# A change to a kernel

A Trainium2 kernel in raw Bass. Each change is traced through the code before it is run; then its result is given, and at the end why.

## The inputs

From the reference program:

~~~python
kernel_name = 'mk_adj_preln_d2_adj_64_abb032'
_drawn_inputs = setup_inputs
def setup_inputs(seed: int = 0):
    np.random.seed(seed)
    _w = jnp.asarray
    def _rec_inputs():
        import jax
        import jax.numpy as jnp
        _gk = jax.random.key(seed)
        x = -0.006082 + 1.001 * jax.random.normal(jax.random.fold_in(_gk, 1), (8192, 64), jnp.float32)
        _a = jax.random.bernoulli(jax.random.fold_in(_gk, 2), 0.000976562, (8192, 8192))
        _a = jnp.logical_or(_a, jnp.swapaxes(_a, -1, -2))
        _a = jnp.logical_or(_a, jnp.eye(8192, dtype=bool))
        adj = _a.astype(jnp.int32)
        return x, adj
    x, adj = _rec_inputs()
    def _L0_gnn_setup():
        import jax, jax.numpy as jnp
        import numpy as np
        ALPHA = 0.2
        NEG_INF = -9000000000000000.0
        key = jax.random.key(seed)
        k1, k2, k3, k4 = jax.random.split(key, 4)
        N, F_IN, F_OUT = (1024, 64, 64)
        h = jax.random.normal(k1, (N, F_IN), dtype=jnp.float32)
        adj = jax.random.randint(k2, (N, N), 0, 2, dtype=jnp.int32)
        lim_W = 1.414 * np.sqrt(6.0 / (F_IN + F_OUT))
        W = jax.random.uniform(k3, (F_IN, F_OUT), minval=-lim_W, maxval=lim_W, dtype=jnp.float32)
        lim_a = 1.414 * np.sqrt(6.0 / (2 * F_OUT + 1))
        a = jax.random.uniform(k4, (2 * F_OUT, 1), minval=-lim_a, maxval=lim_a, dtype=jnp.float32)
        return {'h': h, 'adj': adj, 'W': W, 'a': a}
    _L0_gnn_all = _L0_gnn_setup()
    _L0_gnn_in = {k: v for k, v in _L0_gnn_all.items() if k in ('W', 'a', )}
    del _L0_gnn_all
    def _L1_gnn_setup():
        import jax, jax.numpy as jnp
        import numpy as np
        N = 8192
        F_IN = 64
        F_OUT = 64
        ALPHA = 0.2
        NEG_INF = -9000000000000000.0
        key = jax.random.key(seed)
        k1, k2, k3, k4 = jax.random.split(key, 4)
        h = jax.random.normal(k1, (N, F_IN), dtype=jnp.float32)
        adj = jax.random.randint(k2, (N, N), 0, 2, dtype=jnp.int32)
        W = jax.random.normal(k3, (F_OUT, F_IN), dtype=jnp.float32) * (1.0 / np.sqrt(F_IN))
        a = jax.random.normal(k4, (2 * F_OUT,), dtype=jnp.float32) * (1.0 / np.sqrt(2 * F_OUT))
        return {'h': h, 'adj': adj, 'W': W, 'a': a}
    _L1_gnn_all = _L1_gnn_setup()
    _L1_gnn_in = {k: v for k, v in _L1_gnn_all.items() if k in ('W', 'a', )}
    del _L1_gnn_all
    return {
        "x": x,
        "adj": adj,
        "L0_gnn_W": _L0_gnn_in["W"],
        "L0_gnn_a": _L0_gnn_in["a"],
        "L1_gnn_W": _L1_gnn_in["W"],
        "L1_gnn_a": _L1_gnn_in["a"],
    }
def setup_inputs(seed=0):
    import zlib
    import numpy as np
    out = dict(_drawn_inputs(seed))
    spreads = {}
    factors = {}
    for name, (base, spread) in spreads.items():
        noise = np.random.default_rng([zlib.crc32(name.encode()), seed]).standard_normal(out[name].shape)
        drawn = base * np.exp(spread * noise) if base else spread * noise
        out[name] = jnp.asarray(drawn.astype(out[name].dtype))
    for name, factor in factors.items():
        out[name] = (out[name] * factor).astype(out[name].dtype)
    return out
~~~

## The kernel

This version passes the check below. Parts that the changes do not touch are left out, as marked.

~~~python
from contextlib import ExitStack
import numpy as np
import concourse.bass as bass
from concourse import mybir
ALU = mybir.AluOpType
ACT = mybir.ActivationFunctionType
AX = mybir.AxisListType
F32 = mybir.dt.float32
BF16 = mybir.dt.bfloat16
FP16 = mybir.dt.float16
FP8 = mybir.dt.float8e4
I32 = mybir.dt.int32
U16 = mybir.dt.uint16
U8 = mybir.dt.uint8
P = 128
LEAK = 0.2
EPS = 1e-5
BITS = 16
MARK = 0x40
MARKS = 0x4040
STEEP = 1e20
SPREAD = 12.0
TALL = 16.0
SEED = 2.0 ** -80
FAR = 1e30
def gat2_kernel(nc, x, adj, w0, a0, w1, a1, out):
    N, F = x.shape
    TILES = N // P
    GT = 4
    GROUP = GT * P
    GROUPS = N // GROUP
    GTS = (4, 8)
    LGROUPS = tuple(TILES // gt for gt in GTS)
    CTS = (8, 4)
    CHUNKS = tuple(TILES // ct for ct in CTS)
    UTS = (32, 16)
    UNPACKED = 2
    CPU = 4
    BLOCK = CTS[0] * GTS[0] * P
    LAYER = (0, LGROUPS[0] * CHUNKS[0])
    WPT = P // BITS
    LW = 1024
    LT = LW // P
    STEPS = N // LW
    GSTEPS = GT * STEPS
    PACE = GSTEPS // CHUNKS[0]
    AHEAD = 6 * PACE
    NAT = 8
    STAGES = 8
    OWN_BANKS = 2
    H = F + 1
    PARTS = 2
    PIECE = PARTS * H
    COLS = (0, PIECE, 2 * PIECE, 3 * PIECE)
    TOP = 2.0 ** 14
    QT = TILES // 4
    QB = QT // GT
    SB = 8
    SPLITS = TILES // SB
    TOG = 4
    EARLY = 3
    SPANS = (((0, 4),), ((0, EARLY), (EARLY, 4)))
    TURN = (0, 4)
    PROJ = (2, 6)
    ALL = 2 * GSTEPS
    FINISH = 6
# ... lines 67 to 69 left out
    def steps_at(c, limit):
        return [s for s in range(AHEAD + c * PACE, AHEAD + (c + 1) * PACE) if s < limit]
    def words_at(c, limit):
        done = [s + 1 for s in range(AHEAD + (c - 2) * PACE, AHEAD + (c - 1) * PACE) if (s + 1) % STEPS == 0]
        return [d // STEPS - 1 for d in done if d <= limit]
    def own_tiles(L, g, c):
        if L == 1:
            return int(c % 4 != 3 and not (isinstance(g, int) and g == 0 and c < 4))
        return int(c % 2 == 1 or (isinstance(g, int) and g >= GROUPS - 2))
# ... lines 79 to 91 left out
    def chunk(L, g, c):
        return g * CHUNKS[L] + (LAYER[L] + c)
    def where(L, r, e, side):
        if L == 0:
            return r, e
        q = 2 * r + e
        early = q < 3 * OWN_BANKS
        return q // 3 + (6 if early and side else 0), q % 3
    def last_in_bank(L, r, side):
        bank = where(L, r, 1, side)[0]
        return max(k for k in range(GTS[L]) if bank in (where(L, k, 0, side)[0], where(L, k, 1, side)[0]))
    with ExitStack() as ctx:
        def sb(name, shape, dt):
            return ctx.enter_context(nc.sbuf_tensor(name, shape, dt))
        def sem(name):
            return ctx.enter_context(nc.semaphore(name))
        x1 = nc.dram_tensor("x1_scratch", (N, F), F32)
        s_dram = nc.dram_tensor("s_scratch", (2, N), F32)
        d_dram = nc.dram_tensor("d_scratch", (2, N), F32)
        y_general = nc.dram_tensor("y_general", (2, N, F), F32)
        psum = ctx.enter_context(nc.psum_tensor("psum", [P, 8, 512], F32))
# ... lines 113 to 149 left out
        uv = sb("uv", [P, 2, TILES], F32)
# ... lines 151 to 163 left out
        def later(width):
            at[0] += width
            assert at[0] <= (STAGES + NAT) * LW // 2
            return stage_f[:, at[0] - width:at[0]]
# ... lines 168 to 172 left out
        sums_of = (sums0, sums1)
        total_of = (total0, total1)
        x_tiles = (x_tile0, x_tile1)
        y_tiles = (y_tile0, y_tile1)
        hneg_of = (hneg0, hneg1)
        th_of = (th0, th1)
        ex_of = (ex0, ex1)
        tmp_of = (tmp0, tmp1)
        rden_of = (rden0, rden1)
# ... lines 182 to 199 left out
        LC = 8
        vlow = toggle[:, :].bitcast(F32).rearrange("p (c j) -> p c j", j=LW)
        vhigh = work_f[:, TILES * F:2 * TILES * F].rearrange("p (c j) -> p c j", j=LW)
        scores = [vlow[:, c, :] if c < LC // 2 else vhigh[:, c - LC // 2, :] for c in range(LC)]
        nat = natural.rearrange("p s w -> p (s w)").bitcast(U8)
        adj_chunk = nat[:, 0:4 * LW].bitcast(I32)
        masked_d = nat[:, 0:4 * LW].bitcast(F32)
        d_row = nat[:, 4 * LW:8 * LW].bitcast(F32)
        leaked = d_row
# ... lines 209 to 211 left out
        chunk_max = small[:, 2 * P:2 * P + LC]
        chunk_sum = small[:, 2 * P + LC:2 * P + 2 * LC]
        col = [small[:, 3 * P + k:3 * P + k + 1] for k in range(6)]
        s_cur, row_max, row_leak, minus_max, row_sum, row_inv = col
# ... lines 216 to 256 left out
        chunk_used = sem("chunk_used")
        unpacked = sem("unpacked")
        anded = sem("anded")
        masks_ready = sem("masks_ready")
        bank_done = sem("bank_done")
        bank_free = sem("bank_free")
        sums_free = sem("sums_free")
        neg_ready = sem("neg_ready")
        tanh_ready = sem("tanh_ready")
        finish_step = sem("finish_step")
        y_ready = sem("y_ready")
        xt_in = sem("xt_in")
        y_stored = sem("y_stored")
        def pair(name):
            return [sem(f"{name}_{l}") for l in range(2)]
        unsafe_ready = sem("unsafe_ready")
        gen_d_turn = pair("gen_d_turn")
        gen_d_copied = pair("gen_d_copied")
        gen_d_stored = pair("gen_d_stored")
        gen_x_in = pair("gen_x_in")
        gen_in = pair("gen_in")
        gen_masked = pair("gen_masked")
        gen_scores = pair("gen_scores")
        gen_probs = pair("gen_probs")
        gen_turned = pair("gen_turned")
        gen_lhs = pair("gen_lhs")
        gen_mm = pair("gen_mm")
        gen_neg = pair("gen_neg")
        gen_tanh = pair("gen_tanh")
        gen_y = pair("gen_y")
        gen_y_stored = pair("gen_y_stored")
        gen_fixed = pair("gen_fixed")
        gen_step = pair("gen_step")
        def when_unsafe(eng, L, body):
            eng.wait_ge(unsafe_ready, L + 1)
            flag_value = eng.value_load(unsafe[0:1, L:L + 1], min_val=0, max_val=2)
            with eng.If(flag_value > 0):
                body()
        def settled(eng):
            eng.sem_inc(apart, 1)
        adj_t = adj.rearrange("(r p) (l w) -> r p l w", p=P, w=LW)
        block = ctx.enter_context(nc.Block())
        src_of = [x, x1[:, :]]
        dst_of = [x1[:, :], out]
        @block.sync
        def _(sp):
# ... lines 303 to 307 left out
            def load_x(L, q0, q1):
                src = src_of[L].rearrange("(t p) f -> p t f", p=P)
                for q in range(q0, q1):
                    sp.dma_start(xall[L][:, q * QT:(q + 1) * QT, :], src[:, q * QT:(q + 1) * QT, :]).then_inc(x_in[q], 16)
            def store_s(L):
                sp.wait_ge(s_copied, L + 1)
                sp.dma_start(s_dram[L].rearrange("(t p) -> t p", p=P), s_turned).then_inc(s_stored, 16)
                sp.wait_ge(s_stored, 16 * (L + 1))
            def move(L, g):
                gg = g + L * LGROUPS[0]
                gt = GTS[L]
                src = src_of[L].rearrange("(t p) f -> p t f", p=P)
                dst = dst_of[L].rearrange("(t p) f -> p t f", p=P)
                if not (isinstance(g, int) and gg == 0):
                    sp.wait_ge(finish_step, gg * FINISH)
                settled(sp)
                sp.dma_start(x_tiles[L][:, :, :], src[:, bass.ds(g * gt, gt), :]).then_inc(xt_in, 16)
                sp.wait_ge(y_ready, gg + 1)
                settled(sp)
                sp.dma_start(dst[:, bass.ds(g * gt, gt), :], y_tiles[L][:, :, :]).then_inc(y_stored, 16)
                sp.wait_ge(y_stored, (gg + 1) * 16)
                settled(sp)
            def load_row(L, g):
                gg = g + L * LGROUPS[0]
                rows = GTS[L] * P
                if not (isinstance(g, int) and g + L == 0):
                    sp.wait_ge(row_in, gg * 16)
                into = s_rows[L]
                sp.dma_start(into[:, g % 2, :] if isinstance(g, int) else into[:, bass.ds(g % 2, 1), :].rearrange("p o i -> p (o i)"),
                             s_dram[L:L + 1, bass.ds(g * rows, rows)].to_broadcast((P, rows))).then_inc(row_in, 16)
            def general(L):
                sp.wait_ge(gen_d_copied[L], 1)
                sp.dma_start(d_dram[L].rearrange("(t p) -> t p", p=P), d_turned).then_inc(gen_d_stored[L], 16)
                sp.wait_ge(gen_d_stored[L], 16)
                with sp.Fori(0, TILES) as r:
                    sp.dma_start(x_gen, src_of[L].rearrange("(t p) f -> t p f", p=P)[bass.ds(r, 1)]
                                 .rearrange("t p f -> (t p) f")).then_inc(gen_x_in[L], 16)
                    for c in range(LC):
                        sp.wait_ge(gen_masked[L], r * LC + (c + 1))
                        settled(sp)
                        sp.dma_start(adj_chunk, adj_t[bass.ds(r, 1), :, c, :].rearrange("r p w -> (r p) w")
                                     ).then_inc(gen_in[L], 16)
                        sp.dma_start(d_row, d_dram[L:L + 1, c * LW:(c + 1) * LW].to_broadcast((P, LW))
                                     ).then_inc(gen_in[L], 16)
                    sp.wait_ge(gen_y[L], r + 1)
                    settled(sp)
                    sp.dma_start(y_general[L].rearrange("(t p) f -> t p f", p=P)[bass.ds(r, 1)]
                                 .rearrange("t p f -> (t p) f"), y_gen).then_inc(gen_y_stored[L], 16)
                    sp.wait_ge(gen_y_stored[L], (r + 1) * 16)
                    settled(sp)
            def replace(L, q0, q1, nth):
                rows = slice(q0 * QT * P, q1 * QT * P)
                sp.dma_start(dst_of[L][rows, :], y_general[L][rows, :]).then_inc(gen_fixed[L], 16)
                sp.wait_ge(gen_fixed[L], 16 * nth)
            load_x(0, 0, 4)
# ... lines 363 to 368 left out
            with sp.Fori(2, GROUPS) as g:
                sp.wait_ge(masks_ready, (g - 1) * CHUNKS[0])
                settled(sp)
                load_row(0, g)
# ... lines 373 to 378 left out
            when_unsafe(sp, 0, lambda: replace(0, EARLY, 4, 2))
            load_x(1, EARLY, 4)
            store_s(1)
            when_unsafe(sp, 1, lambda: general(1))
            load_row(1, 0)
            load_row(1, 1)
            with sp.Fori(2, LGROUPS[1]) as g:
                sp.wait_ge(masks_ready, (g - 1) * CHUNKS[1] + LAYER[1])
                settled(sp)
                load_row(1, g)
                move(1, g - 2)
            move(1, LGROUPS[1] - 2)
            move(1, LGROUPS[1] - 1)
            when_unsafe(sp, 1, lambda: replace(1, 0, 4, 1))
        @block.scalar
        def _(act):
            act.sem_inc(stored, 2)
            act.sem_inc(bank_free, GT)
            def store_words(g, k):
                r = g * GT + k
                act.wait_ge(packed, (r + 1) * STEPS + NAT)
                settled(act)
                nc.scalar.copy(words[:, :, bass.ds(r * WPT, WPT)],
                               psum[:, 4 + k % 2, 0:TILES * WPT].rearrange("p (t w) -> p t w", t=TILES)
                               ).then_inc(stored, 1)
            def square_of(L, q):
                act.wait_ge(centred, 4 * L + q + 1)
                if L == 1 and q >= 2:
                    act.wait_ge(var_sums, 4 * L + q - 1)
                nc.scalar.activation(square[L][q], xall[L][:, q * QT:(q + 1) * QT, :], ACT.Square
                                     ).then_inc(squared, 1)
            def root(L, span):
                q0, q1 = SPANS[L][span]
                t = slice(q0 * QT, q1 * QT)
                act.wait_ge(var_ready, L + span + 1)
                nc.scalar.activation(std[:, t], var[:, t], ACT.Sqrt).then_inc(std_ready, 1)
            def rectify(L, b0, b1):
                for b in range(b0, b1):
                    act.wait_ge(turned, L * GROUPS + b + 1)
                    nc.scalar.activation(ht[:, b % 2, :], psum[:, TURN[L] + b % 2, 0:2 * P], ACT.Relu
                                         ).then_inc(ht_ready, 1)
                    if L == 0 and b % 8 == 7:
                        store_words(0, b // 8)
            def prepare(L):
                act.wait_ge(s_turn, L + 1)
                nc.scalar.copy(s_turned, psum[0:TILES, TURN[L], 0:P]).then_inc(s_copied, 1)
                act.wait_ge(exp_in, L + 1)
                nc.scalar.activation(dg[:, 0, :], sd[:, :, 1], ACT.Exp, bias=shift[:, 0:1])
                nc.scalar.activation(dg[:, 1, :], sd[:, :, 1], ACT.Exp, bias=shift[:, 1:2], scale=LEAK)
                nc.scalar.activation(uv[:, 0, :], zc[:, 2, :], ACT.Exp)
                nc.scalar.activation(uv[:, 1, :], zc[:, 3, :], ACT.Exp).then_inc(exp_ready, 1)
                when_unsafe(act, L, lambda: general(L))
                def round_off(i):
                    for k in range(2):
                        for e in range(2):
                            act.wait_ge(scaled[e], i * 2 + (L * SPLITS + k + 1))
                            settled(act)
                            nc.scalar.copy(parts[e][:, bass.ds((i * 2 + k) * SB, SB), 0, 0:F],
                                           rest[:, e, k, :, :]).then_inc(hi_ready[e], 1)
# ... lines 438 to 446 left out
            def general(L):
                act.wait_ge(gen_d_turn[L], 1)
                nc.scalar.copy(d_turned, psum[0:TILES, TURN[L] + 1, 0:P]).then_inc(gen_d_copied[L], 1)
                with act.Fori(0, TILES) as r:
                    for c in range(LC):
                        act.wait_ge(gen_scores[L], r * LC + (c + 1))
                        settled(act)
                        nc.scalar.activation(scores[c], scores[c], ACT.Exp, bias=minus_max).then_inc(gen_probs[L], 1)
                    for c in range(LC):
                        act.wait_ge(gen_turned[L], r * LC + (c + 1))
                        act.wait_ge(gen_mm[L], r * LC + (c + 1))
                        settled(act)
                        nc.scalar.copy(probs_t, psum[:, 0:2, :].rearrange("p b (t i) -> p (b t) i", i=P)
                                       ).then_inc(gen_lhs[L], 1)
                    act.wait_ge(gen_neg[L], r + 1)
                    settled(act)
                    nc.scalar.activation(th0[:, 0, :], hneg0[:, 0, :], ACT.Tanh, scale=0.5).then_inc(gen_tanh[L], 1)
                act.wait_ge(gen_y[L], TILES)
# ... lines 465 to 475 left out
            def take_sums(L, g, side):
                gt = GTS[L]
                act.wait_ge(sums_free, g + (L * LGROUPS[0] + 1))
                for r in range(gt):
                    last = last_in_bank(L, r, side)
                    if last < gt - 1:
                        act.wait_ge(bank_done, g * (gt - 1) + (L * LGROUPS[0] * (GTS[0] - 1) + last + 1))
                    else:
                        act.wait_ge(chunk_used, chunk(L, g, CHUNKS[L] - 1) + (TOG + 1))
                    settled(act)
                    for e in range(2):
                        bank, third = where(L, r, e, side)
                        ins = nc.scalar.activation(sums_of[L][:, r, PARTS * e:PARTS * (e + 1), :].rearrange("p k h -> p (k h)"),
                                                   psum[:, bank, COLS[third]:COLS[third + 1]], ACT.Copy,
                                                   scale=uv[:, e, bass.ds(g * GTS[L] + r, 1)])
                    ins.then_inc(bank_free, 1)
            def tanh(L, g):
                act.wait_ge(neg_ready, g + (L * LGROUPS[0] + 1))
                settled(act)
                nc.scalar.activation(th_of[L][:, :, :], hneg_of[L][:, :, :], ACT.Tanh, scale=0.5)
                nc.scalar.activation(ex_of[L][:, :, :], hneg_of[L][:, :, :], ACT.Exp).then_inc(tanh_ready, 1)
            def group(L, g, limit, first, side=0):
                act.wait_ge(row_in, (g + (L * LGROUPS[0] + 1)) * 16)
                for c in range(CHUNKS[L]):
                    signs(L, g, c)
                    if L == 0:
                        for k in words_at(c, limit):
                            store_words(g + 1, k)
                    if not first:
                        if L == 0 and c == 1:
                            take_sums(0, g - 1, 0)
                        if L == 0 and c == 5:
                            tanh(0, g - 1)
                        if L == 1 and c == 2:
                            take_sums(1, g - 1, 1 - side)
                        if L == 1 and c == 13:
                            tanh(1, g - 1)
# ... lines 513 to 528 left out
            root(1, 0)
            rectify(1, 0, (EARLY - 1) * QB)
            square_of(1, EARLY)
            rectify(1, (EARLY - 1) * QB, EARLY * QB)
            root(1, 1)
            rectify(1, EARLY * QB, GROUPS)
            prepare(1)
            group(1, 0, 0, True)
            with act.Fori(0, LGROUPS[1] // 2 - 1) as h:
                group(1, h * 2 + 1, 0, False, 1)
                group(1, h * 2 + 2, 0, False, 0)
            group(1, LGROUPS[1] - 1, 0, False, 1)
            take_sums(1, LGROUPS[1] - 1, 1)
            tanh(1, LGROUPS[1] - 1)
        @block.gpsimd
        def _(pool):
            nc.gpsimd.memset(ident[:, :], 0.0).then_inc(const_pool, 1)
            pool.wait_ge(const_pool, 1)
            nc.gpsimd.affine_select(out=ident[:, :], in_=ident[:, :], compare_op=ALU.not_equal, fill=1.0, base=0,
                                    pattern=[[-1, P]], channel_multiplier=1).then_inc(const_pool, 1)
            def load_adj(row_tile, first_step, steps=range(STEPS)):
                for s in steps:
                    slot = s % STAGES
                    pool.wait_ge(conv, first_step + (s + 1))
                    pool.dma_start(stage[:, slot, :], adj_t[bass.ds(row_tile, 1), :, s, :].rearrange("r p w -> (r p) w")
                                 ).then_inc(stage_in[slot], 16)
            def reduce_tops(L):
                pool.wait_ge(dmax_part, L + 1)
                nc.gpsimd.partition_all_reduce(top[:, :], tops[:, :], P,
                                               bass.bass_isa.ReduceOp.max).then_inc(dmax_ready, 1)
            pool.wait_ge(x_in[2], 16)
            for r in range(GT - 1):
                load_adj(r, r * STEPS)
            load_adj(GT - 1, (GT - 1) * STEPS, range(0, STEPS // 2))
            reduce_tops(0)
            load_adj(GT - 1, (GT - 1) * STEPS, range(STEPS // 2, STEPS))
            with pool.Fori(GT, TILES) as r:
                load_adj(r, r * STEPS)
            reduce_tops(1)
        @block.vector
        def _(dve):
# ... lines 570 to 575 left out
            def link(ins):
                links[0] += 1
                ins.then_inc(chain, 1)
                dve.wait_ge(chain, links[0])
# ... lines 580 to 602 left out
            def convert(eights, s):
                dve.wait_ge(stage_in[s % STAGES], (eights + (s // STAGES + 1)) * 16)
                dve.wait_ge(packed, eights * 8 + (s + 1))
                nc.vector.tensor_scalar(natural[:, s % NAT, :], stage[:, s % STAGES, :], 0.0, None,
                                        ALU.is_gt).then_inc(conv, 1)
            def centre(L, q):
                t = slice(q * QT, (q + 1) * QT)
                dve.wait_ge(x_in[q], 16 * (L + 1))
                link(nc.vector.tensor_reduce(mean[:, t], xall[L][:, t, :], AX.X, ALU.add))
                link(nc.vector.tensor_scalar(mean[:, t], mean[:, t], -1.0 / F, None, ALU.mult))
                nc.vector.tensor_tensor(xall[L][:, t, :], xall[L][:, t, :],
                                        mean[:, t].unsqueeze(2).to_broadcast((P, QT, F)),
                                        ALU.add).then_inc(centred, 1)
            def spread_of(L, q):
                t = slice(q * QT, (q + 1) * QT)
                dve.wait_ge(squared, 4 * L + q + 1)
                nc.vector.tensor_reduce(var[:, t], square[L][q], AX.X, ALU.add).then_inc(var_sums, 1)
            def variance(L, span):
                q0, q1 = SPANS[L][span]
                t = slice(q0 * QT, q1 * QT)
                dve.wait_ge(var_sums, 4 * L + q1)
                nc.vector.tensor_scalar(var[:, t], var[:, t], 1.0 / F, EPS, ALU.mult, ALU.add).then_inc(var_ready, 1)
            def invert_std(L, span):
                q0, q1 = SPANS[L][span]
                t = slice(q0 * QT, q1 * QT)
                dve.wait_ge(std_ready, L + span + 1)
                link(nc.vector.reciprocal(rstd[:, t], std[:, t]))
                link(nc.vector.tensor_tensor(newton[:, t], rstd[:, t], rstd[:, t], ALU.mult))
                link(nc.vector.tensor_tensor(newton[:, t], newton[:, t], var[:, t], ALU.mult))
                link(nc.vector.tensor_scalar(newton[:, t], newton[:, t], -0.5, 1.5, ALU.mult, ALU.add))
                link(nc.vector.tensor_tensor(rstd[:, t], rstd[:, t], newton[:, t], ALU.mult))
# ... lines 634 to 710 left out
            def plant(L, n):
                if n == 0:
                    dve.wait_ge(whmean_mm, L + 1)
                    nc.vector.tensor_reduce(seed[:, 0:F], psum[:, PROJ[L] + 1, 0:8 * F].rearrange("p (t f) -> p f t", t=8),
                                            AX.X, ALU.add).then_inc(seed_step, 1)
                else:
                    dve.wait_ge(seed_step, L * 8 + n)
                if n == 1:
                    nc.vector.tensor_scalar(seed[:, 0:F], seed[:, 0:F], SEED / N, None, ALU.mult).then_inc(seed_step, 1)
                if n in (2, 4, 6):
                    nc.vector.tensor_copy(seed_part[:, :], seed[:, :]).then_inc(seed_step, 1)
                if n == 3:
                    nc.vector.tensor_scalar(seed_sum[:, :], seed_part[:, :], ident[:, 0:1], None, ALU.mult)
                if n in (5, 7):
                    ins = nc.vector.scalar_tensor_tensor(seed_sum[:, :], seed_part[:, :], ident[:, n // 2 - 1:n // 2],
                                                         seed_sum[:, :], ALU.mult, ALU.add)
                    if n == 7:
                        ins.then_inc(seed_step, 1)
                if n in (3, 5):
                    nc.vector.tensor_tensor(seed[:, :], seed[:, :], seed_part[:, :], ALU.subtract).then_inc(seed_step, 1)
                if n == 8:
                    for k in range(3):
                        ins = nc.vector.tensor_copy(seed_w[:, COLS[k]:COLS[k] + H], seed_sum[:, :])
                    ins.then_inc(seed_ready, 1)
                    nc.vector.memset(seed[:, F:H], SEED)
            GEN_STEPS = 5 * LC + 6 + 3 * LC + 3 + 7
            def general(L):
                dve.sem_inc(gen_masked[L], 1)
                with dve.Fori(0, TILES) as r:
                    done = [0]
                    def link(ins):
                        done[0] += 1
                        ins.then_inc(gen_step[L], 1)
                        dve.wait_ge(gen_step[L], r * GEN_STEPS + done[0])
                    for c in range(LC):
                        dve.wait_ge(gen_in[L], r * (LC * 32) + (c + 1) * 32)
                        link(nc.vector.tensor_scalar(scores[c], adj_chunk, 0, None, ALU.is_gt))
                        link(nc.vector.tensor_tensor(masked_d, scores[c], d_row, ALU.mult))
                        link(nc.vector.tensor_scalar(scores[c], scores[c], FAR, -FAR, ALU.mult, ALU.add))
                        link(nc.vector.tensor_tensor(scores[c], scores[c], masked_d, ALU.add))
                        dve.sem_inc(gen_masked[L], 1)
                        link(nc.vector.tensor_reduce(chunk_max[:, c:c + 1], scores[c], AX.X, ALU.max))
                    link(nc.vector.tensor_copy(s_cur, sd[:, bass.ds(r, 1), 0]))
                    link(nc.vector.tensor_reduce(row_max, chunk_max, AX.X, ALU.max))
                    link(nc.vector.tensor_tensor(row_max, row_max, s_cur, ALU.add))
                    link(nc.vector.tensor_scalar(row_leak, row_max, LEAK, None, ALU.mult))
                    link(nc.vector.tensor_tensor(row_max, row_max, row_leak, ALU.max))
                    link(nc.vector.tensor_scalar(minus_max, row_max, -1.0, None, ALU.mult))
                    for c in range(LC):
                        link(nc.vector.tensor_scalar(scores[c], scores[c], s_cur, None, ALU.add))
                        link(nc.vector.tensor_scalar(leaked, scores[c], LEAK, None, ALU.mult))
                        link(nc.vector.tensor_tensor(scores[c], scores[c], leaked, ALU.max))
                        dve.sem_inc(gen_scores[L], 1)
                    for c in range(LC):
                        dve.wait_ge(gen_probs[L], r * LC + (c + 1))
                        ins = nc.vector.tensor_reduce(chunk_sum[:, c:c + 1], scores[c], AX.X, ALU.add)
                    link(ins)
                    link(nc.vector.tensor_reduce(row_sum, chunk_sum, AX.X, ALU.add))
                    link(nc.vector.reciprocal(row_inv, row_sum))
                    dve.wait_ge(gen_mm[L], (r + 1) * LC + 1)
                    link(nc.vector.tensor_scalar(y_gen, psum[:, 2, 0:F], row_inv, None, ALU.mult))
                    nc.vector.tensor_scalar(hneg0[:, 0, :], y_gen, 0.0, None, ALU.min).then_inc(gen_neg[L], 1)
                    dve.wait_ge(gen_tanh[L], r + 1)
                    link(nc.vector.tensor_scalar(hneg0[:, 0, :], th0[:, 0, :], -0.5, 0.5, ALU.mult, ALU.add))
                    link(nc.vector.reciprocal(hneg0[:, 0, :], hneg0[:, 0, :]))
                    link(nc.vector.tensor_tensor(hneg0[:, 0, :], hneg0[:, 0, :], th0[:, 0, :], ALU.mult))
                    link(nc.vector.tensor_scalar(y_gen, y_gen, 0.0, None, ALU.max))
                    link(nc.vector.tensor_tensor(y_gen, y_gen, hneg0[:, 0, :], ALU.add))
                    dve.wait_ge(gen_x_in[L], (r + 1) * 16)
                    link(nc.vector.tensor_tensor(y_gen, y_gen, x_gen, ALU.add))
                    dve.sem_inc(gen_y[L], 1)
                    assert done[0] == GEN_STEPS, done[0]
            def unpack(L, g, u):
                n = chunk(L, g, (u - 1) * CPU)
                if not (isinstance(g, int) and n <= 0):
                    dve.wait_ge(chunk_used, n + TOG)
                gt, ut = GTS[L], UTS[L]
                half = CPU * BLOCK
# ... lines 789 to 798 left out
            def own_signs(L, g, c):
                dve.wait_ge(chunk_used, chunk(L, g, c) + 1)
                dve.wait_ge(row_in, (g + (L * LGROUPS[0] + 1)) * 16)
                row = (s_rows[L][:, g % 2, :] if isinstance(g, int)
                       else s_rows[L][:, bass.ds(g % 2, 1), :].rearrange("p o i -> p (o i)"))
# ... lines 804 to 808 left out
            def masks(L, g, c, between):
# ... lines 810 to 819 left out
                if c % CPU == 0:
                    dve.wait_ge(unpacked, g * (CHUNKS[L] // CPU) + ((LAYER[L] + c) // CPU + 1))
                nc.vector.tensor_tensor(pos, edge, pos, ALU.bitwise_and).then_inc(anded, 1)
                between(1)
# ... lines 824 to 827 left out
                between(2)
            def finish(L, g, step):
                gg = g + L * LGROUPS[0]
                gt = GTS[L]
                before = gg * FINISH
                parts4, sum1, inv, h, hn = sums_of[L], total_of[L], rden_of[L], tmp_of[L], hneg_of[L]
                if step == 0:
                    dve.wait_ge(bank_free, g * gt + (L * TILES + gt + GT))
                    nc.vector.tensor_tensor(parts4[:, :, 0:2, :], parts4[:, :, 0:2, :], parts4[:, :, 2:4, :],
                                            ALU.add).then_inc(finish_step, 1)
                if step == 1:
                    dve.wait_ge(finish_step, before + 1)
                    nc.vector.tensor_tensor(sum1[:, :, :], parts4[:, :, 0, :], parts4[:, :, 1, :],
                                            ALU.add).then_inc(finish_step, 1)
                if step == 2:
                    dve.wait_ge(finish_step, before + 2)
                    dve.sem_inc(sums_free, 1)
                    nc.vector.reciprocal(inv[:, :, :], sum1[:, :, F:H]).then_inc(finish_step, 1)
                if step == 3:
                    dve.wait_ge(finish_step, before + 3)
                    nc.vector.tensor_tensor(h[:, :, :], sum1[:, :, 0:F], inv[:, :, :].to_broadcast((P, gt, F)),
                                            ALU.mult).then_inc(finish_step, 1)
                if step == 4:
                    dve.wait_ge(finish_step, before + 4)
                    nc.vector.tensor_scalar(hn[:, :, :], h[:, :, :], 0.0, None, ALU.min).then_inc(neg_ready, 1)
                if step == 5:
                    dve.wait_ge(tanh_ready, gg + 1)
                    nc.vector.scalar_tensor_tensor(hn[:, :, :], ex_of[L][:, :, :], 1.0, th_of[L][:, :, :], ALU.add,
                                                   ALU.mult).then_inc(finish_step, 1)
                if step == 6:
                    dve.wait_ge(xt_in, (gg + 1) * 16)
                    nc.vector.scalar_tensor_tensor(h[:, :, :], h[:, :, :], 0.0, x_tiles[L][:, :, :], ALU.max,
                                                   ALU.add).then_inc(finish_step, 1)
                if step == 7:
                    dve.wait_ge(finish_step, before + FINISH)
                    if not (isinstance(g, int) and gg == 0):
                        dve.wait_ge(y_stored, gg * 16)
                    nc.vector.tensor_tensor(y_tiles[L][:, :, :], hn[:, :, :], h[:, :, :], ALU.add).then_inc(y_ready, 1)
            def finish_between(L, g, c, k):
                if L == 0:
                    if c == 3:
                        finish(0, g, k)
                    if c == 4 and k < 2:
                        finish(0, g, 3 + k)
                    if c == 6 and k > 0:
                        finish(0, g, 4 + k)
                    if c == 7 and k == 0:
                        finish(0, g, 7)
                elif k == 1:
                    if 5 <= c < 10:
                        finish(1, g, c - 5)
                    if c == 11:
                        finish(1, g, 6)
                    if c == 14:
                        finish(1, g, 5)
                    if c == 15:
                        finish(1, g, 7)
            def group(L, g, limit, first):
                if L == 0:
                    dve.wait_ge(stored, g * GT + (GT + 2))
                for c in range(CHUNKS[L]):
                    if c % CPU == 0:
                        unpack(L, g, c // CPU)
                    def between(k):
                        if L == 0:
                            for s in steps_at(c, limit)[(0, 1, 2)[k]:(1, 2, PACE)[k]]:
                                convert((g + 1) * (GSTEPS // 8), s)
                        if not first:
                            finish_between(L, g - 1, c, k)
                    masks(L, g, c, between)
# ... lines 898 to 929 left out
            for i in range(EARLY - 1):
                take_wh(1, i)
            centre(1, EARLY)
            take_wh(1, EARLY - 1)
            spread_of(1, EARLY)
            variance(1, 1)
            invert_std(1, 1)
            take_wh(1, EARLY)
            prepare(1)
            group(1, 0, 0, True)
            with dve.Fori(1, LGROUPS[1]) as g:
                group(1, g, 0, False)
            for step in (0, 1, 2, 3, 4, 6, 5, 7):
                finish(1, LGROUPS[1] - 1, step)
        @block.tensor
        def _(pe):
            pe.sem_inc(packed, NAT)
            pe.sem_inc(chunk_used, TOG)
            def constants():
                pe.wait_ge(const_in, 96)
                pe.wait_ge(const_pool, 2)
                for l in range(2):
                    ins = nc.tensor.transpose(psum[0:F, 0, l * F:(l + 1) * F], wrow[:, l, :], ident[0:F, 0:F])
                ins.then_inc(const_pe, 1)
                pe.wait_ge(const_dve, 3)
                nc.tensor.matmul(psum[0:F, 1, 0:2], wcol[:, 0, :], acol[:, 0, :], start=True, stop=True)
# ... lines 956 to 959 left out
            def pack(g, s):
                step = g * GSTEPS + s
                k = s // STEPS
                pe.wait_ge(conv, step + (STAGES + 1))
                if s % STEPS == 0:
                    pe.wait_ge(stored, g * GT + k + 1)
# ... lines 966 to 973 left out
                def turn(b):
                    if b % QB == 0:
                        pe.wait_ge(centred, 4 * L + b // QB + 1)
                    for j in range(GT // 2):
                        t = b * GT + 2 * j
                        ins = nc.tensor.transpose(psum[:, TURN[L] + b % 2, j * P:(j + 1) * P],
                                                  xall[L][:, t:t + 2, :].rearrange("p t f -> p (t f)"), ident[:, :])
                    ins.then_inc(turned, 1)
                def project(b):
                    pe.wait_ge(ht_ready, L * GROUPS + b + 1)
                    pe.wait_ge(wh_free, L * GROUPS + b + 1)
                    for j in range(GT // 2):
                        ins = nc.tensor.matmul(psum[:, PROJ[L] + b % 2, j * 2 * (F + 2):(j + 1) * 2 * (F + 2)],
                                               ht[:, b % 2, j * P:(j + 1) * P],
                                               waug[:, L, :, :].rearrange("p k f -> p (k f)"),
                                               start=True, stop=True)
                    ins.then_inc(wh_mm, 1)
# ... lines 991 to 1018 left out
            def general(L):
                nc.tensor.transpose(psum[0:TILES, TURN[L] + 1, 0:P], sd[:, :, 1], ident[:, :]).then_inc(gen_d_turn[L], 1)
                pe.sem_inc(gen_mm[L], 1)
                with pe.Fori(0, TILES) as r:
                    for c in range(LC):
                        pe.wait_ge(gen_probs[L], r * LC + (c + 1))
                        settled(pe)
                        for k in range(LT):
                            ins = nc.tensor.transpose(psum[:, k // 4, (k % 4) * P:(k % 4 + 1) * P],
                                                      scores[c][:, k * P:(k + 1) * P], ident[:, :])
                        ins.then_inc(gen_turned[L], 1)
                        pe.wait_ge(gen_lhs[L], r * LC + (c + 1))
                        settled(pe)
                        for k in range(LT):
                            t = c * LT + k
                            ins = nc.tensor.matmul(psum[:, 2, 0:F], probs_t[:, k, :], wh[:, t, :],
                                                   start=t == 0, stop=t == TILES - 1)
                        ins.then_inc(gen_mm[L], 1)
# ... lines 1037 to 1050 left out
            def group(L, g, limit, side=0):
                for c in range(CHUNKS[L]):
                    n = chunk(L, g, c)
                    if L == 0:
                        for s in steps_at(c, limit)[:2]:
                            pack(g + 1, s)
                    pe.wait_ge(masks_ready, n + 1)
                    settled(pe)
                    for r in range(GTS[L]):
                        if c == 0:
                            seed_bank(L, g, r, side)
                        for j in range(CTS[L]):
                            t = c * CTS[L] + j
                            for e, mask in ((0, tog[L][:, c % TOG, j, r * P:(r + 1) * P]),
                                            (1, bits[L][:, (c // CPU) % UNPACKED, (c % CPU) * CTS[L] + j, r * P:(r + 1) * P])):
                                bank, third = where(L, r, e, side)
                                ins = nc.tensor.matmul(psum[:, bank, COLS[third]:COLS[third + 1]], mask.bitcast(FP8),
                                                       parts[e][:, t, :, :].rearrange("p k h -> p (k h)"),
                                                       start=False, stop=(c == CHUNKS[L] - 1 and j == CTS[L] - 1),
                                                       skip_group_check=True)
                        if c == CHUNKS[L] - 1 and r < GTS[L] - 1:
                            ins.then_inc(bank_done, 1)
                    ins.then_inc(chunk_used, 1)
                    if L == 0:
                        for s in steps_at(c, limit)[2:]:
                            pack(g + 1, s)
# ... lines 1077 to 1093 left out
_INS = ["x", "adj", "L0_gnn_W", "L0_gnn_a", "L1_gnn_W", "L1_gnn_a"]
def kernel(**inputs):
# ... lines 1096 to 1100 left out
    for name in _INS:
        a = np.ascontiguousarray(inputs[name])
        arrays[f"in_{name}_dram"] = a
        args.append(nc.dram_tensor(f"in_{name}_dram", a.shape, _mybir.dt.from_np(a.dtype), kind="ExternalInput").ap())
    args.append(nc.dram_tensor("out_dram", inputs["x"].shape, _mybir.dt.float32, kind="ExternalOutput").ap())
# ... lines 1106 to 1109 left out
~~~

## The check

Each version is built for the chip and then run in the instruction-level simulator with its race detector on. The run must end, and the outputs must be finite and agree with the reference within bounds. A version can fail by a data race, a semaphore race, a deadlock, NaN or inf, wrong values, a read of memory that it has not written, or a refusal by the build. The simulator fills memory that was never written with NaN and refuses most reads of bytes that still belong to an earlier tile. The race detector takes semaphore waits and drains, with what follows from them, as order. Queue order serves between TensorE's matmuls and transposes, except in the row-tile case below; on another engine it does not order a compute instruction's write after an earlier compute instruction's read, whatever the distance. It also counts as data races, when nothing orders them, two engines on one PSUM bank and 32-partition quadrant, reads included; two matmuls from different row tiles of one tiling mode into one bank and quadrant; and two Pool instructions in which different Q7 cores both read or both write the same 16 partitions, the cores being counted from each operand's start partition. A wait on an engine's compute instruction covers its earlier compute instructions. Most reads of SBUF or PSUM bytes last written under another tensor's name are refused, padding included.

## Change 1, to the kernel above

~~~diff
--- before.py
+++ after.py
@@ -267,6 +267,12 @@
         y_ready = sem("y_ready")
         xt_in = sem("xt_in")
         y_stored = sem("y_stored")
+        tail_act = sem("tail_act")
+        tail_dve = sem("tail_dve")
+        tail_step = sem("tail_step")
+        tail_neg = sem("tail_neg")
+        tail_tanh = sem("tail_tanh")
+        tail_y = sem("tail_y")
         def pair(name):
             return [sem(f"{name}_{l}") for l in range(2)]
         unsafe_ready = sem("unsafe_ready")
@@ -287,6 +293,14 @@
         gen_y_stored = pair("gen_y_stored")
         gen_fixed = pair("gen_fixed")
         gen_step = pair("gen_step")
+        LAST = LGROUPS[1] - 1
+        TAIL = GTS[1] // 2
+        def tail_row_done(eng, r):
+            last = last_in_bank(1, r, 1)
+            if last < GTS[1] - 1:
+                eng.wait_ge(bank_done, LAST * (GTS[1] - 1) + (LGROUPS[0] * (GTS[0] - 1) + last + 1))
+            else:
+                eng.wait_ge(chunk_used, chunk(1, LAST, CHUNKS[1] - 1) + (TOG + 1))
         def when_unsafe(eng, L, body):
             eng.wait_ge(unsafe_ready, L + 1)
             flag_value = eng.value_load(unsafe[0:1, L:L + 1], min_val=0, max_val=2)
@@ -388,7 +402,15 @@
                 load_row(1, g)
                 move(1, g - 2)
             move(1, LGROUPS[1] - 2)
-            move(1, LGROUPS[1] - 1)
+            sp.wait_ge(finish_step, (LGROUPS[0] + LAST) * FINISH)
+            sp.dma_start(x_tiles[1][:, :, :], src_of[1].rearrange("(t p) f -> p t f", p=P)[:, LAST * GTS[1]:TILES, :]
+                         ).then_inc(xt_in, 16)
+            for h in range(2):
+                t0 = LAST * GTS[1] + h * TAIL
+                sp.wait_ge(tail_y, h + 1)
+                sp.dma_start(dst_of[1].rearrange("(t p) f -> p t f", p=P)[:, t0:t0 + TAIL, :],
+                             y_tiles[1][:, h * TAIL:(h + 1) * TAIL, :]).then_inc(y_stored, 16)
+            sp.wait_ge(y_stored, (LGROUPS[0] + LAST + 2) * 16)
             when_unsafe(sp, 1, lambda: replace(1, 0, 4, 1))
         @block.scalar
         def _(act):
@@ -538,8 +560,18 @@
                 group(1, h * 2 + 1, 0, False, 1)
                 group(1, h * 2 + 2, 0, False, 0)
             group(1, LGROUPS[1] - 1, 0, False, 1)
-            take_sums(1, LGROUPS[1] - 1, 1)
-            tanh(1, LGROUPS[1] - 1)
+            act.wait_ge(sums_free, LAST + (LGROUPS[0] + 1))
+            for r in range(GTS[1]):
+                tail_row_done(act, r)
+                bank, third = where(1, r, 0, 1)
+                nc.scalar.activation(sums_of[1][:, r, 0:PARTS, :].rearrange("p k h -> p (k h)"),
+                                     psum[:, bank, COLS[third]:COLS[third + 1]], ACT.Copy,
+                                     scale=uv[:, 0, LAST * GTS[1] + r:LAST * GTS[1] + r + 1]).then_inc(tail_act, 1)
+            for h in range(2):
+                rows = slice(h * TAIL, (h + 1) * TAIL)
+                act.wait_ge(tail_neg, h + 1)
+                nc.scalar.activation(th_of[1][:, rows, :], hneg_of[1][:, rows, :], ACT.Tanh, scale=0.5)
+                nc.scalar.activation(ex_of[1][:, rows, :], hneg_of[1][:, rows, :], ACT.Exp).then_inc(tail_tanh, 1)
         @block.gpsimd
         def _(pool):
             nc.gpsimd.memset(ident[:, :], 0.0).then_inc(const_pool, 1)
@@ -733,38 +765,53 @@
                         ins = nc.vector.tensor_copy(seed_w[:, COLS[k]:COLS[k] + H], seed_sum[:, :])
                     ins.then_inc(seed_ready, 1)
                     nc.vector.memset(seed[:, F:H], SEED)
-            GEN_STEPS = 5 * LC + 6 + 3 * LC + 3 + 7
+            GEN_STEPS = 5 * LC + 6 + 3 * LC + LC + 2 + 7
+            HALF = LC // 2
             def general(L):
                 dve.sem_inc(gen_masked[L], 1)
                 with dve.Fori(0, TILES) as r:
                     done = [0]
-                    def link(ins):
+                    def link(ins, rolled=0):
                         done[0] += 1
                         ins.then_inc(gen_step[L], 1)
-                        dve.wait_ge(gen_step[L], r * GEN_STEPS + done[0])
-                    for c in range(LC):
-                        dve.wait_ge(gen_in[L], r * (LC * 32) + (c + 1) * 32)
-                        link(nc.vector.tensor_scalar(scores[c], adj_chunk, 0, None, ALU.is_gt))
-                        link(nc.vector.tensor_tensor(masked_d, scores[c], d_row, ALU.mult))
-                        link(nc.vector.tensor_scalar(scores[c], scores[c], FAR, -FAR, ALU.mult, ALU.add))
-                        link(nc.vector.tensor_tensor(scores[c], scores[c], masked_d, ALU.add))
-                        dve.sem_inc(gen_masked[L], 1)
-                        link(nc.vector.tensor_reduce(chunk_max[:, c:c + 1], scores[c], AX.X, ALU.max))
+                        dve.wait_ge(gen_step[L], rolled + (r * GEN_STEPS + done[0]))
+                    def quarter_of(region, c):
+                        return region[:, bass.ds(c, 1), :].rearrange("p o j -> p (o j)")
+                    for half, region in enumerate((vlow, vhigh)):
+                        settled(dve)
+                        with dve.Fori(0, HALF) as c:
+                            score = quarter_of(region, c)
+                            dve.wait_ge(gen_in[L], r * (LC * 32) + (c * 32 + (half * HALF + 1) * 32))
+                            link(nc.vector.tensor_scalar(score, adj_chunk, 0, None, ALU.is_gt), c * 5)
+                            link(nc.vector.tensor_tensor(masked_d, score, d_row, ALU.mult), c * 5)
+                            link(nc.vector.tensor_scalar(score, score, FAR, -FAR, ALU.mult, ALU.add), c * 5)
+                            link(nc.vector.tensor_tensor(score, score, masked_d, ALU.add), c * 5)
+                            dve.sem_inc(gen_masked[L], 1)
+                            link(nc.vector.tensor_reduce(chunk_max[:, bass.ds(c + half * HALF, 1)], score, AX.X, ALU.max),
+                                 c * 5)
+                        done[0] += 5 * (HALF - 1)
                     link(nc.vector.tensor_copy(s_cur, sd[:, bass.ds(r, 1), 0]))
                     link(nc.vector.tensor_reduce(row_max, chunk_max, AX.X, ALU.max))
                     link(nc.vector.tensor_tensor(row_max, row_max, s_cur, ALU.add))
                     link(nc.vector.tensor_scalar(row_leak, row_max, LEAK, None, ALU.mult))
                     link(nc.vector.tensor_tensor(row_max, row_max, row_leak, ALU.max))
                     link(nc.vector.tensor_scalar(minus_max, row_max, -1.0, None, ALU.mult))
-                    for c in range(LC):
-                        link(nc.vector.tensor_scalar(scores[c], scores[c], s_cur, None, ALU.add))
-                        link(nc.vector.tensor_scalar(leaked, scores[c], LEAK, None, ALU.mult))
-                        link(nc.vector.tensor_tensor(scores[c], scores[c], leaked, ALU.max))
-                        dve.sem_inc(gen_scores[L], 1)
-                    for c in range(LC):
-                        dve.wait_ge(gen_probs[L], r * LC + (c + 1))
-                        ins = nc.vector.tensor_reduce(chunk_sum[:, c:c + 1], scores[c], AX.X, ALU.add)
-                    link(ins)
+                    for half, region in enumerate((vlow, vhigh)):
+                        settled(dve)
+                        with dve.Fori(0, HALF) as c:
+                            score = quarter_of(region, c)
+                            link(nc.vector.tensor_scalar(score, score, s_cur, None, ALU.add), c * 3)
+                            link(nc.vector.tensor_scalar(leaked, score, LEAK, None, ALU.mult), c * 3)
+                            link(nc.vector.tensor_tensor(score, score, leaked, ALU.max), c * 3)
+                            dve.sem_inc(gen_scores[L], 1)
+                        done[0] += 3 * (HALF - 1)
+                    for half, region in enumerate((vlow, vhigh)):
+                        settled(dve)
+                        with dve.Fori(0, HALF) as c:
+                            dve.wait_ge(gen_probs[L], r * LC + (c + half * HALF + 1))
+                            link(nc.vector.tensor_reduce(chunk_sum[:, bass.ds(c + half * HALF, 1)], quarter_of(region, c),
+                                                         AX.X, ALU.add), c)
+                        done[0] += HALF - 1
                     link(nc.vector.tensor_reduce(row_sum, chunk_sum, AX.X, ALU.add))
                     link(nc.vector.reciprocal(row_inv, row_sum))
                     dve.wait_ge(gen_mm[L], (r + 1) * LC + 1)
@@ -863,6 +910,51 @@
                     if not (isinstance(g, int) and gg == 0):
                         dve.wait_ge(y_stored, gg * 16)
                     nc.vector.tensor_tensor(y_tiles[L][:, :, :], hn[:, :, :], h[:, :, :], ALU.add).then_inc(y_ready, 1)
+            tail_order = []
+            def tail_rows(h):
+                for r in range(h * TAIL, (h + 1) * TAIL):
+                    tail_row_done(dve, r)
+                    bank, third = where(1, r, 1, 1)
+                    nc.vector.tensor_scalar(sums_of[1][:, r, PARTS:2 * PARTS, :].rearrange("p k h -> p (k h)"),
+                                            psum[:, bank, COLS[third]:COLS[third + 1]],
+                                            uv[:, 1, LAST * GTS[1] + r:LAST * GTS[1] + r + 1], None, ALU.mult
+                                            ).then_inc(tail_dve, 1)
+            def tail(h, step):
+                rows = slice(h * TAIL, (h + 1) * TAIL)
+                parts4, sum1, inv, ht1, hn = (sums_of[1][:, rows], total_of[1][:, rows], rden_of[1][:, rows], tmp_of[1][:, rows],
+                                              hneg_of[1][:, rows])
+                def counts(ins):
+                    tail_order.append((h, step))
+                    ins.then_inc(tail_step, 1)
+                def wait_step(k):
+                    dve.wait_ge(tail_step, tail_order.index((h, k)) + 1)
+                if step == 0:
+                    dve.wait_ge(tail_act, (h + 1) * TAIL)
+                    dve.wait_ge(tail_dve, (h + 1) * TAIL)
+                    counts(nc.vector.tensor_tensor(parts4[:, :, 0:2, :], parts4[:, :, 0:2, :], parts4[:, :, 2:4, :], ALU.add))
+                if step == 1:
+                    wait_step(0)
+                    counts(nc.vector.tensor_tensor(sum1, parts4[:, :, 0, :], parts4[:, :, 1, :], ALU.add))
+                if step == 2:
+                    wait_step(1)
+                    counts(nc.vector.reciprocal(inv, sum1[:, :, F:H]))
+                if step == 3:
+                    wait_step(2)
+                    counts(nc.vector.tensor_tensor(ht1, sum1[:, :, 0:F], inv.to_broadcast((P, TAIL, F)), ALU.mult))
+                if step == 4:
+                    wait_step(3)
+                    nc.vector.tensor_scalar(hn, ht1, 0.0, None, ALU.min).then_inc(tail_neg, 1)
+                if step == 5:
+                    dve.wait_ge(xt_in, (LGROUPS[0] + LGROUPS[1]) * 16)
+                    counts(nc.vector.scalar_tensor_tensor(ht1, ht1, 0.0, x_tiles[1][:, rows, :], ALU.max, ALU.add))
+                if step == 6:
+                    dve.wait_ge(tail_tanh, h + 1)
+                    counts(nc.vector.scalar_tensor_tensor(hn, ex_of[1][:, rows, :], 1.0, th_of[1][:, rows, :], ALU.add,
+                                                          ALU.mult))
+                if step == 7:
+                    wait_step(6)
+                    dve.wait_ge(y_stored, (LGROUPS[0] + LAST) * 16)
+                    nc.vector.tensor_tensor(y_tiles[1][:, rows, :], hn, ht1, ALU.add).then_inc(tail_y, 1)
             def finish_between(L, g, c, k):
                 if L == 0:
                     if c == 3:
@@ -939,8 +1031,19 @@
             group(1, 0, 0, True)
             with dve.Fori(1, LGROUPS[1]) as g:
                 group(1, g, 0, False)
-            for step in (0, 1, 2, 3, 4, 6, 5, 7):
-                finish(1, LGROUPS[1] - 1, step)
+            dve.wait_ge(sums_free, LAST + (LGROUPS[0] + 1))
+            tail_rows(0)
+            for step in range(2):
+                tail(0, step)
+            tail_rows(1)
+            for step in range(2, 5):
+                tail(0, step)
+                tail(1, step - 2)
+            for step in range(5, 8):
+                tail(1, step - 2)
+                tail(0, step)
+            for step in range(6, 8):
+                tail(1, step)
         @block.tensor
         def _(pe):
             pe.sem_inc(packed, NAT)
~~~

### Trace

1. The hunks in order.
 - Semaphores: `tail_act`, `tail_dve`, `tail_step`, `tail_neg`, `tail_tanh` and `tail_y` are added.
 - Helper: `LAST`, `TAIL` and `tail_row_done(eng, r)`, which waits on `bank_done` or `chunk_used`.
 - Sync: the last `move(1, ...)` becomes one load into `x_tiles[1]` and two half stores, over `xt_in`, `tail_y` and `y_stored`.
 - Scalar: the last `take_sums` now copies only e=0 from PSUM into `sums_of[1][:, r, 0:PARTS]`. Tanh and Exp go by halves.
 - Vector `general`: the static loops become `Fori` loops over `vlow` and `vhigh`, and `GEN_STEPS` changes.
 - Vector tail: `tail_rows` copies e=1 from PSUM, and `tail` does the finish steps by halves.
 - Vector end: the final `finish` loop is replaced by an interleaving of `tail` steps.

2. Constants: TILES = 8192/128 = 64, so `LGROUPS` = (16, 8) and `CHUNKS` = (8, 16). `LAST` = 7 and `TAIL` = 4. The last row r=7 waits `chunk_used >= chunk(1, 7, 15) + 5`. `LAYER[1]` = 16*8 = 128, so this is 7*16 + 143 + 5 = 260. PE starts the semaphore at TOG = 4 and adds 128 + 128 = 256, which gives 260. This is met.
 For `bank_done`, layer 0 gives 16*3 = 48 and the seven earlier layer-1 groups give 49. With last = 1 the target is 7*7 + 48 + 1 + 1 = 99, which is the second row of the last group. This is right.

3. Sync. The load waits `finish_step >= 23*6 = 138`. Each finished group gives six increments (steps 0, 1, 2, 3, 5, 6), so 16 + 7 groups give 138. Does this cover the last reader of `x_tiles[1]`? That reader is step 6 of group 6, itself one of the counted increments. The load brings `xt_in` to 24*16, and `tail` step 5 waits for `(16 + 8)*16`. The two match.
 `y_stored` stands at 23*16 after `move(1, 6)`. Two stores make 25*16, and the final wait is `(16 + 7 + 2)*16`. Two DMAs share the semaphore, but the wait asks for their full sum, so early increments of one cannot stand in for the other. The DVE wait `(16 + 7)*16` comes before `tail_y` can release the first half store, so it is met only by old increments.

4. PSUM banks of the tail. `group(1, LGROUPS[1] - 1, ..., 1)` uses side 1. From `where`: q = 2r + e, early if q < 6, bank = q//3 + 6 when early, else q//3.
 - r=0: q 0 and 1, both bank 6.
 - r=1: q 2 in bank 6, q 3 in bank 7.
 - r=2: q 4 and 5, both bank 7.
 - r=3: q 6 and 7, both bank 2.
 - r=4: q 8 in bank 2, q 9 in bank 3.
 - r=5: q 10 and 11, both bank 3.
 - r=6: q 12 and 13, both bank 4.
 - r=7: q 14 in bank 4, q 15 in bank 5.

5. Who reads them? Scalar executes `tail_row_done(act, r)`, `where(1, r, 0, 1)`, then `nc.scalar.activation(... psum[:, bank, ...])`. Vector executes `tail_row_done(dve, r)`, `where(1, r, 1, 1)`, then `nc.vector.tensor_scalar(... psum[:, bank, ...])`.
 For r=0 both read bank 6 on all 128 partitions: Scalar takes `COLS[0]:COLS[1]` and Vector takes `COLS[1]:COLS[2]`. The columns are disjoint, but the bank and the quadrants are shared.

6. Does anything order the two reads? Scalar first waits `sums_free >= 24`, then `bank_done >= 99`. Vector waits exactly the same two values.
 `tail_act` is incremented by Scalar, but Vector waits on it only in `tail(0, 0)`, after all of `tail_rows(0)`. `tail_dve` is never waited on by Scalar. Scalar's next wait on a Vector semaphore is `tail_neg`, after all eight of its rows.
 So Vector's r=0 read and Scalar's r=0 read follow the same PE instruction with no edge between them. The same holds for r=2 in bank 7 and r=3 in bank 2. In the second half, `tail(0, 0)` waits `tail_act >= 4`, which orders only Scalar's rows 0 to 3 before Vector's rows 4 to 7. Rows 5 and 6 still meet Scalar's reads in banks 3 and 4.

7. Is read against read harmless? The Trainium skill's page "PSUM — Partial Sum Buffer" says that a ScalarE read with a VectorE read on one bank and quadrant raises `PSUM_COLLISION` even at disjoint columns. It also says that colliding readers mostly get wrong data. The check counts this as a data race, reads included. Before the change one engine read both e=0 and e=1 in `take_sums`, so this pair is new. The suspicion stands.

8. PE against the readers: `last_in_bank(1, 0, 1)` = 1, so bank 6 is read only after PE's row 1 of the last chunk, and PE goes on in banks 7, 2, 3, 4 and 5. No conflict there.

9. The same-engine order of `tail` on DVE. The sequence is (0,0) (0,1), rows(1), (0,2) (1,0), (0,3) (1,1), (0,4) (1,2), (1,3) (0,5), (1,4) (0,6), (1,5) (0,7), (1,6) (1,7).
 Step (0,5) rewrites `ht1`, which (0,4) reads. (1,3) has waited for (1,2), issued after (0,4), so this is covered.
 Step (1,5) rewrites the rows that (1,4) reads. Between them stand only `tail_tanh >= 1`, which follows half 0, and an already met `xt_in`. No printed wait covers (1,4). The old final `finish` had steps 4 and 6 next to each other with only `xt_in` between, so whether the detector reports this pair is less certain than step 7. It would be the same kind of fault.
 (0,7) waits (0,6), issued after (0,5), and (1,7) waits (1,6), issued after (1,5). Both are covered.

10. Does the tail finish? `tail_neg` 1 comes from (0,4) and 2 from (1,4). `tail_tanh` 1 needs only `tail_neg` 1, and Scalar's eight row copies need only PE. (0,6) comes after (0,4), so no cycle appears.

11. `general` on Vector. `GEN_STEPS` = 40 + 6 + 24 + 8 + 2 + 7 = 87. `done` runs 5 + 15 per half, giving 40, then 46, 70, 78, 80 and 87. For c=3 in the first half the last link waits `15 + r*87 + 5`, which is 20, and the second half starts at 21. The counts agree.
 `gen_in` in the second half at c=0 waits `(4 + 1)*32`, which is right. `gen_probs` in the second half waits `c + 5`, also right. The dynamic slices stay inside `vlow` and `vhigh`, four quarters each.
 The lines of `prepare`, which set the flag and order `uv` for Vector, are partly left out. Scalar's write of `uv` does precede `exp_ready`.

12. Weighing. The bank sharing of steps 5 to 7 has no ordering edge on any schedule, and for r=0 both engines are released by the same `bank_done` value. It is met in the last group of layer 1, with r=0 in bank 6 as the first pair. The `ht1` write after read in step 9 is second, and less sure. Nothing found stops the build or the run earlier. The forecast is a data race between Scalar and Vector on a PSUM bank.

Verdict before the run: it fails with a data race (chance of passing: 4 in 100).

### Result

The version failed with a data race.

~~~text
PsumBankConflict: PSUM bank conflict (core 0): Activation READ(psum) and the earlier DVE READ(psum) both use PSUM bank 6, partitions 0-31, and nothing orders them: the earlier instruction is DVE instruction #2200 and engine Activation is only synchronized with DVE instructions through #2199.
Prior Instruction I-5108 : DVE TensorScalarPtr wait:S[bank_done]>=99 out=[dt.float32@stream_set+2178:[[8192, 128], [1, 130]]] in=[dt.float32@psum_set+3202:[[4096, 128], [1, 130]], dt.float32@uv_set+120:[[128, 128], [1, 1]]] op0=AluOpType.mult reverse0=False op1=AluOpType.bypass reverse1=False apply_transpose=False is_tensor_scalar_addr=False is_scalar_tensor_tensor=False is_tensor_tensor_scan=False negate_second_output=False  update:S[tail_dve]++1
Current Instruction I-2262 : ACT Activation wait:S[bank_done]>=99 out=[dt.float32@stream_set+2048:[[8192, 128], [1, 130]]] in=[dt.float32@psum_set+3072:[[4096, 128], [1, 130]], 0, dt.float32@uv_set+56:[[128, 128], [1, 1]], 0] func=ActivationFunctionType.Copy  update:S[tail_act]++1
~~~

## Trying a fix

Steps 5 and 6 found it: I-5108 on Vector and I-2262 on Scalar read columns 130 and 0 of bank 6 after the same `bank_done` value of 99. Giving each tail bank one reader separates them. Step 9's uncovered `ht1` rewrite is mended too.

~~~diff
--- before.py
+++ after.py
@@ -296,4 +296,8 @@
         LAST = LGROUPS[1] - 1
         TAIL = GTS[1] // 2
+        def tail_reads(parity, h):
+            return [(r, e) for r in range(h * TAIL, (h + 1) * TAIL) for e in range(2) if where(1, r, e, 1)[0] % 2 == parity]
+        def tail_count(parity, h):
+            return sum(len(tail_reads(parity, k)) for k in range(h + 1))
         def tail_row_done(eng, r):
             last = last_in_bank(1, r, 1)
@@ -562,10 +566,10 @@
             group(1, LGROUPS[1] - 1, 0, False, 1)
             act.wait_ge(sums_free, LAST + (LGROUPS[0] + 1))
-            for r in range(GTS[1]):
+            for r, e in tail_reads(0, 0) + tail_reads(0, 1):
                 tail_row_done(act, r)
-                bank, third = where(1, r, 0, 1)
-                nc.scalar.activation(sums_of[1][:, r, 0:PARTS, :].rearrange("p k h -> p (k h)"),
+                bank, third = where(1, r, e, 1)
+                nc.scalar.activation(sums_of[1][:, r, PARTS * e:PARTS * (e + 1), :].rearrange("p k h -> p (k h)"),
                                      psum[:, bank, COLS[third]:COLS[third + 1]], ACT.Copy,
-                                     scale=uv[:, 0, LAST * GTS[1] + r:LAST * GTS[1] + r + 1]).then_inc(tail_act, 1)
+                                     scale=uv[:, e, LAST * GTS[1] + r:LAST * GTS[1] + r + 1]).then_inc(tail_act, 1)
             for h in range(2):
                 rows = slice(h * TAIL, (h + 1) * TAIL)
@@ -913,10 +917,10 @@
             tail_order = []
             def tail_rows(h):
-                for r in range(h * TAIL, (h + 1) * TAIL):
+                for r, e in tail_reads(1, h):
                     tail_row_done(dve, r)
-                    bank, third = where(1, r, 1, 1)
-                    nc.vector.tensor_scalar(sums_of[1][:, r, PARTS:2 * PARTS, :].rearrange("p k h -> p (k h)"),
+                    bank, third = where(1, r, e, 1)
+                    nc.vector.tensor_scalar(sums_of[1][:, r, PARTS * e:PARTS * (e + 1), :].rearrange("p k h -> p (k h)"),
                                             psum[:, bank, COLS[third]:COLS[third + 1]],
-                                            uv[:, 1, LAST * GTS[1] + r:LAST * GTS[1] + r + 1], None, ALU.mult
+                                            uv[:, e, LAST * GTS[1] + r:LAST * GTS[1] + r + 1], None, ALU.mult
                                             ).then_inc(tail_dve, 1)
             def tail(h, step):
@@ -930,6 +934,6 @@
                     dve.wait_ge(tail_step, tail_order.index((h, k)) + 1)
                 if step == 0:
-                    dve.wait_ge(tail_act, (h + 1) * TAIL)
-                    dve.wait_ge(tail_dve, (h + 1) * TAIL)
+                    dve.wait_ge(tail_act, tail_count(0, h))
+                    dve.wait_ge(tail_dve, tail_count(1, h))
                     counts(nc.vector.tensor_tensor(parts4[:, :, 0:2, :], parts4[:, :, 0:2, :], parts4[:, :, 2:4, :], ALU.add))
                 if step == 1:
@@ -946,4 +950,5 @@
                     nc.vector.tensor_scalar(hn, ht1, 0.0, None, ALU.min).then_inc(tail_neg, 1)
                 if step == 5:
+                    dve.wait_ge(tail_neg, h + 1)
                     dve.wait_ge(xt_in, (LGROUPS[0] + LGROUPS[1]) * 16)
                     counts(nc.vector.scalar_tensor_tensor(ht1, ht1, 0.0, x_tiles[1][:, rows, :], ALU.max, ALU.add))
~~~

Scalar now reads only banks 6, 2 and 4, and Vector only 7, 3 and 5. Their counts are 5 then 9, and 3 then 7; `tail_count` gives these to both waits. Each row's wait covers both its banks, since the banks finish in row order. The wait on `tail_neg` orders the rewrite of `ht1`. No cycle is added. What remains is a fault in left-out lines or in the parts of the tail not yet run. Chance of passing: 85 in 100.

The patched version passed the check.

The pass confirms that one reader per bank is clean in the simulator; the patched version was not run on a chip. The patch cures the fault and keeps both engines copying out of PSUM, giving up the even four-four split of the first half, which is now five pieces to three; the second half still has four and four. The `tail_neg` wait was not tested alone. It is surplus for half 0, where the wait of `tail(1, 3)` for `tail(1, 2)` already covers the read of `ht1`, so only half 1 gains order.

## Why change 1 failed

The deciding rule is that two engines may not be in one PSUM bank and quadrant unordered, reads included. The check's rules state it, and so does the PSUM page of the Trainium skill. In the passing kernel `take_sums` kept both reads of every row on Scalar, so no second engine read these sums.

A chip would be harmed if the reads overlap in time: the page reports `PSUM_COLLISION` for Scalar and Vector reads even at disjoint columns, with mostly wrong data (this kernel not run on a chip).

The trace in hindsight. The forecast was right, but three sentences are false in detail. Step 3 says that the Vector wait on `y_stored` comes before `tail_y` can release the first half store. That holds for `tail(0, 7)` only: `tail(1, 7)` makes the same wait after `tail_y` 1. The count was already reached at `tail(0, 7)`, and the stores' increments come after the counted ones, so there is no race. Step 6 says that Vector waits on `tail_act` only in `tail(0, 0)`, while `tail(1, 0)` waits on it too; that wait comes after `tail_rows(1)`, so it orders none of Vector's reads. Step 10 says that Scalar's row copies need only PE, while they also wait on `sums_free`, which Vector increments in step 2 of `finish`, before its tail, so no cycle follows. Steps 4 to 6 decided it.

Step 9 named a second suspect, the rewrite of `ht1` by (1,5) after the read by (1,4). The first run stopped before that pair could be judged, and the patched version has a wait on `tail_neg` between the two. The kernel before the change passed with steps 4 and 6 of its last `finish` in the same order and only `xt_in` between them, and no printed line explains why. The remark in step 11 on the order of `uv` for Vector rested on left-out lines of `prepare`. The pass also leaves the counts of steps 3 and 10 uncontradicted. The waits of step 11 lie in `general`, which runs only when the `unsafe` flag is set.

To carry over. When PSUM evacuation is split between Scalar and Vector, tabulate the bank of every piece and give each bank to one engine, or order the two reads. Disjoint columns, and a shared wait on the matmul, do not separate them.
